# A change to a kernel

A Trainium2 kernel in raw Bass. Each change is traced through the code before it is run; then its result is given, and at the end why.

## The inputs

From the reference program:

~~~python
kernel_name = 'mk_cond_resid_d2_seqx_r4_93dc9a'
~~~

The reference program's inputs, by name, type and shape:

~~~text
x: float32 [16, 256, 256]
cond_256: float32 [16, 64]
mask_SxS_bk1: bool [256, 256]
L0_cond_Wq: float32 [256, 256]
L0_cond_Wk: float32 [256, 256]
L0_cond_Wv: float32 [256, 256]
L0_cond_Wo: float32 [256, 256]
L0_cond_g1w: float32 [256, 64]
L0_cond_g1b: float32 [256]
L0_cond_b1w: float32 [256, 64]
L0_cond_b1b: float32 [256]
L0_cond_g2w: float32 [256, 64]
L0_cond_g2b: float32 [256]
L0_cond_b2w: float32 [256, 64]
L0_cond_b2b: float32 [256]
L0_cond_gate_w: float32 [1024, 256]
L0_cond_hid_w: float32 [1024, 256]
L0_cond_out_w: float32 [256, 1024]
L1_cond_Wq: float32 [256, 256]
L1_cond_Wk: float32 [256, 256]
L1_cond_Wv: float32 [256, 256]
L1_cond_Wo: float32 [256, 256]
L1_cond_rms_scale: float32 [256]
L1_cond_Wc: float32 [512, 64]
L1_cond_bc: float32 [512]
~~~

## The kernel

This version passes the check below. Parts that the changes do not touch are left out, as marked.

~~~python
from contextlib import ExitStack
import concourse.bass as bass
from concourse import mybir
F32 = mybir.dt.float32
F32R = mybir.dt.float32r
BF16 = mybir.dt.bfloat16
I32 = mybir.dt.int32
U8 = mybir.dt.uint8
ACT = mybir.ActivationFunctionType
ALU = mybir.AluOpType
AX_X = mybir.AxisListType.X
P = 128
B = 16
T = 256
D = 256
H = 16
DH = D // H
HID = 1024
FC = D // P
TC = T // P
HC = HID // P
DT = 64
EPS = 1e-6
SCORE_SCALE = DH ** -0.5
PARTS = 6 * DH
MASKED = PARTS + 1
ROWS = MASKED + 3
# ... lines 28 to 30 left out
VW = 32
NEG = -1.0e38
VAR_TOP = 3.0e38
# ... lines 34 to 37 left out
FIRST, LAST = -3, 2 * B + 1
SPARE = B + 3
C_G1, C_B1, C_G2, C_B2, C_SHIFT, C_SCALE = 0, 2, 4, 6, 8, 10
CCH = 12
def stages(s):
    def layer(n):
        return None if n < 0 or n >= 2 * B else n // B
    at = {"N": s + 3, "A": s + 2, "V": s + 1, "B1": s + 1, "B2": s, "C": s - 1}
    found = {k: layer(n) for k, n in at.items()}
    found["C2"] = 0 if layer(s - 2) == 0 else None
    found["C3"] = 0 if layer(s - 3) == 0 else None
    found["R"] = 1 if layer(s - 2) == 1 else None
# ... lines 50 to 59 stand in the diff
        if g == 0 and L["A"] == 1:
            uses.append("Q")
        if g == 1 and L["C"] is not None:
            uses += ["T1a", "T1b"]
        if g == 1 and L["B2"] is not None:
            uses.append("sh1")
        if g == 1 and L["A"] == 0:
            uses.append("Q")
        if g == 2 and L["C"] is not None:
            uses.append("T2")
        if g == 3 and L["C"] is not None:
# ... lines 71 to 92 stand in the diff
    USES_BEFORE[_s + 1] = tuple(n + len(u) for n, u in zip(USES_BEFORE[_s], turns_of(_s)))
class Step:
    def __init__(self, s0, turn=None, full=True):
        self.s0, self.turn, self.full = s0, turn, full
        self.par = s0 % 2
        self.L = stages(s0)
        self.s = s0 if turn is None else turn * 2 + s0
    def n(self, ahead):
        return self.s + ahead
    def last(self):
        return Step(self.s0 - 1, self.turn, self.full)
    def bank(self, use):
        in_turn, small = turns_of(self.s0)
        spare = use in small
        at, banks = (small, 1) if spare else (in_turn, 2)
        k = USES_BEFORE[self.s0][spare] + at.index(use)
        before = k // banks
        if self.turn is not None:
            per = (USES_BEFORE[self.s0 + 2][spare] - USES_BEFORE[self.s0][spare]) // banks
            before = self.turn * per + before
        if spare:
            return 2, before
        return k % 2, before
# ... lines 116 to 119 left out
def after(eng, sem, count):
    if isinstance(count, int) and count <= 0:
        return
    eng.wait_ge(sem, count)
def run_steps(eng, step, short=None):
# ... lines 125 to 131 left out
    def layer_1(full):
# ... lines 133 to 137 left out
        for s in range(29, LAST + 1):
            step(Step(s, full=full))
    if short is None:
        layer_1(True)
    else:
        with eng.If(short() == 1):
# ... lines 144 to 150 stand in the diff
            return ctx.enter_context(nc.sbuf_tensor(name, shape, dt))
        def pb(name):
            return ctx.enter_context(nc.psum_tensor(name, [P, 512], F32))
        def sem(name):
            return ctx.enter_context(nc.semaphore(name))
        X = sb("X", [P, B, FC, T], F32)
# ... lines 157 to 167 left out
        nrm = sb("nrm", [P, FC, T], F32)
        xnh = [sb(f"xnh{i}", [P, FC, T], F32R) for i in range(2)]
        xnl = [sb(f"xnl{i}", [P, FC, T], F32R) for i in range(2)]
        dg = sb("dg", [P, 4, P], F32)
        crm = sb("crm", [P, FC, T], F32)
# ... lines 173 to 178 left out
        on = sb("on", [P, TC, H, DH], F32)
# ... lines 180 to 188 left out
        ident = sb("ident", [P, P], F32)
        identb = sb("identb", [P, P], BF16)
        ones = sb("ones", [P, P], F32)
        mean1 = sb("mean1", [P, 1], F32)
        cond = sb("cond", [P, CCH, B], F32)
# ... lines 194 to 199 stand in the diff
        nparts = sb("nparts", [P, TC, 3, 8], BF16)
        rows = sb("rows", [P, T], BF16)
        nT = rows[0:24, :]
        mask_row = rows[32:33, :]
        rsum = sb("rsum", [P, TC, H], F32)
# ... lines 205 to 212 left out
        s1ps = [pb(f"s1ps{i}") for i in range(2)]
        s2ps = [pb(f"s2ps{i}") for i in range(2)]
# ... lines 215 to 220 stand in the diff
        small_loaded = sem("small_loaded")
        raw_hi = sem("raw_hi")
# ... lines 223 to 227 left out
        stack_ones = sem("stack_ones")
# ... lines 229 to 232 left out
        cond_ready = sem("cond_ready")
# ... lines 234 to 238 left out
        sq_n = sem("sq_n")
        sq_c = sem("sq_c")
        z_ready = sem("z_ready")
# ... lines 242 to 248 stand in the diff
        c_affine = sem("c_affine")
        c_hi = sem("c_hi")
# ... lines 251 to 267 left out
        RAW = [
# ... lines 269 to 279 left out
        def flat(ap):
            return ap.rearrange("p a b -> p (a b)")
        block = ctx.enter_context(nc.Block())
        @block.sync
        def _(sp):
            def load_x(n):
                sp.dma_start(X[:, bass.ds(n, 1), :, :].rearrange("p o c t -> p (o c) t"),
                             xT[:, :, bass.ds(n * T, T)].rearrange("c p t -> p c t")).then_inc(x_loaded, 16)
            def load_raw(i):
                src = RAW[i][0]
                if i >= 2:
# ... lines 291 to 296 stand in the diff
            for i, buf in enumerate((y, rest, crm)):
                sp.dma_start(flat(buf[0:DT, :, :]), cond_w[:, 512 * i:512 * (i + 1)]).then_inc(small_loaded, 16)
            load_raw(0)
            for i, src in enumerate((mask, maskT)):
                sp.dma_start(hf[:, i, 0:P].bitcast(I32).rearrange("p (c t) -> p c t", c=TC), src)\
# ... lines 302 to 304 left out
            def write_parts(par, row, parts, written):
                for c in range(FC):
                    dst = bass.AP(scr[par].tensor, (6 * DH * c + row) * 8 * T,
                                  [[T, P], [DH * 8 * T, 3], [1, T]])
                    sp.dma_start(dst, parts[:, :, c, :]).then_inc(written, 16)
            def read_stack(par, half_):
                row = 0
                for parts in (3, 2, 1):
                    k = DH * parts
                    src = bass.AP(scr[par].tensor, half_ * 6 * DH * 8 * T,
                                  [[8 * T, k], [(6 * DH - k) * 8 * T, 2], [1, 8 * T]])
                    dst = stack[par][row:row + k, :, 8 * half_:8 * half_ + 8, :]
                    sp.dma_start(dst.rearrange("r o h t -> r o (h t)"), src).then_inc(stack_loaded[half_], 16)
# ... lines 318 to 322 left out
            def mask_row_in(st, half_):
                if st.s0 in (BRANCH - 1, BRANCH):
                    sp.wait_ge(mask_row_ready, 1)
                    sp.dma_start(kst[st.par][PARTS:MASKED, 8 * half_:8 * half_ + 8, :],
                                 mask_row[:, None, :].to_broadcast([1, 8, T])).then_inc(mask_row_loaded[half_], 16)
            def step(st):
                L, par = st.L, st.par
                registers = []
                def held(count):
                    if isinstance(count, int):
                        return count
                    registers.append(nc.sync.alloc_register(f"held{st.s0}_{len(registers)}"))
                    nc.sync.reg_mov(registers[-1], count)
# ... lines 336 to 341 stand in the diff
                heads_used = [held(UNITS * n_b2 + 8), held(UNITS * n_b2 + 16)]
                rows_used = [held(UNITS * n_b2), held(UNITS * (n_b2 - 1))]
# ... lines 344 to 348 left out
                result_made = held(st.n(-2 - B) + 1)
                def rows_in(half_):
                    after(sp, s2_full, rows_used[half_])
                    after(sp, *rows_made[half_])
# ... lines 353 to 358 stand in the diff
                        after(sp, swap_lo, m)
                        if m == 0:
                            sp.wait_ge(n_lo, B)
                            sp.wait_ge(n_hi, B)
                        sp.dma_start(nrm[:, :, :], w1[m].rearrange("(c p) n -> p c n", p=P)).then_inc(swap_loaded, 16)
                if L["N"] == 0 and st.s0 > FIRST:
                    after(sp, x_loaded, x_before)
                    load_x(n_x)
                if st.s0 == FIRST + 1:
                    load_raw(3)
# ... lines 369 to 374 stand in the diff
                    after(sp, q_low, a_split)
                    write_parts(par, 0, qp, q_written)
                    after(sp, k_low, a_split)
                    write_parts(par, 3 * DH, kp, k_written)
                    after(sp, q_written, a_written)
                    after(sp, k_written, a_written)
                    if L["B2"] is not None:
                        after(sp, s2_full, heads_used[0])
# ... lines 383 to 392 stand in the diff
                    mask_row_in(st, 1)
                    read_stack(par, 1)
# ... lines 395 to 397 left out
            sp.wait_ge(out_stored, 16 * B)
        @block.tensor
        def _(pe):
            mm = nc.tensor.matmul
# ... lines 402 to 407 left out
            for c in range(CCH):
                src = (y, rest, crm)[c // 4][0:DT, :, :].rearrange("p a b -> p (a b)")
                last = mm(acc[:, B * c:B * (c + 1)], src[:, P * (c % 4):P * (c % 4 + 1)],
                          cT[:, 0 if c < 8 else 1, :], start=True, stop=True)
            last.then_inc(cond_mm, 1)
            def open_bank(st, use):
                b, k = st.bank(use)
                after(pe, work_free[b], k)
                return work[b], work_full[b]
            def project_T(out, w, xh, xl, chunks=FC):
                for m in range(FC):
                    for c in range(chunks):
                        last = mm3(out[:, m * T:(m + 1) * T], Wh[:, w, c, P * m:P * (m + 1)],
# ... lines 421 to 511 left out
            def divide_in(st):
                after(pe, oT_ready, 2 * st.n(-1) + 2)
                for qh, use in enumerate(("T1a", "T1b")):
                    bank, full = open_bank(st, use)
                    for j in range(4):
                        last = nc.tensor.transpose(bank[:, P * j:P * (j + 1)], oT[:, j, P * qh:P * (qh + 1)],
                                                   ident[:, :])
                    last.then_inc(full, 1)
            def divide_out(st):
# ... lines 521 to 524 left out
                bank, full = open_bank(st, "T2")
                for m in range(FC):
                    for qh in range(TC):
                        src = on[:, qh, 8 * m:8 * m + 8, :].rearrange("p h d -> p (h d)")
                        last = nc.tensor.transpose(bank[:, T * m + P * qh:T * m + P * (qh + 1)], src,
                                                   ident[:, :])
                last.then_inc(full, 1)
            def value_projection(st):
# ... lines 533 to 535 left out
                bank, full = open_bank(st, "V")
                for t in range(TC):
                    for c in range(FC):
                        last = mm3(bank[:, D * t:D * (t + 1)], xnh[par][:, c, P * t:P * (t + 1)],
                                   xnl[par][:, c, P * t:P * (t + 1)], Wh[:, 2, c, :], Wl[:, 2, c, :],
                                   c == 0, c == FC - 1)
                last.then_inc(full, 1)
            def output_projection(st):
                b, k = st.bank("T2")
                after(pe, work_free[b], k + 1)
                bank, full = open_bank(st, "Wo")
                project_T(bank, 3, oh, ol).then_inc(full, 1)
            def qk_projection(st, use, w):
                after(pe, n_lo, st.n(2) + 1)
                bank, full = open_bank(st, use)
# ... lines 551 to 574 stand in the diff
                out = bank[0:24, 0:P].bitcast(BF16)
                for qh in range(TC):
                    last = nc.tensor.transpose(out[:, P * qh:P * (qh + 1)],
                                               nparts[:, qh, :, :].rearrange("p r h -> p (r h)"), identb[:, :])
                last.then_inc(full, 1)
            def count_hidden():
                pe.wait_ge(counts_in, 1)
                pe.wait_ge(cond_ready, 2)
                for qh in range(TC):
                    last = mm(acc[:, 0:T], ones[:, :], th[:, qh, :], start=qh == 0, stop=qh == TC - 1)
                last.then_inc(counts_ready, 1)
# ... lines 586 to 589 left out
            def step(st):
# ... lines 591 to 596 left out
                if st.s0 == 0:
                    pe.wait_ge(stack_ones, 6)
# ... lines 599 to 602 left out
                if st.s0 == SPARE:
                    pe.wait_ge(x1_ready, B)
                for g in range(SLOTS):
                    if L["C"] is not None:
                        if g == 1:
# ... lines 608 to 614 stand in the diff
                            shift_transpose(st, 0)
                    if g == 0 and L["A"] == 1:
                        query_projection(st)
                    if g == 0 and L["C"] is not None:
# ... lines 619 to 629 left out
                    if g == 3 and L["C"] is not None:
                        if st.s0 - 1 == B:
                            pe.wait_ge(swap_lo, 4)
                        output_projection(st)
                    if g == 1 and L["A"] == 0:
# ... lines 635 to 642 stand in the diff
                        value_projection(st)
                    if L["C2"] is not None:
                        swiglu_up(st, g)
                        if g >= 2:
# ... lines 647 to 657 stand in the diff
            run_steps(nc.tensor, step, short)
        @block.vector
        def _(dve):
            v = nc.vector
            def raw_low(i):
                _, hi, lo = RAW[i]
                dve.wait_ge(raw_loaded[i % 2], 16 * (i // 2 + 1))
                dve.wait_ge(raw_hi, i + 1)
                v.tensor_tensor(lo, flat(raw[i % 2]), hi.bitcast(F32), ALU.subtract).then_inc(raw_lo, 1)
            dve.wait_ge(cond_tanh, 1)
            v.tensor_scalar(cth[:, :], cth[:, :], 0.5, 0.5, ALU.mult, ALU.add).then_inc(setup, 1)
            dve.wait_ge(setup, 1)
            v.tensor_tensor(cT[:, 1, :], cth[:, :], cT[:, 0, :], ALU.mult).then_inc(cond_silu, 1)
            raw_low(0)
            def conditioning():
                dve.wait_ge(cond_mm, 1)
                v.tensor_tensor(cond[:, :, :], acc[:, 0:CCH * B].rearrange("p (c b) -> p c b", c=CCH),
                                cb[:, :][:, :, None].to_broadcast([P, CCH, B]), ALU.add).then_inc(setup, 1)
                dve.wait_ge(setup, 2)
                for c in range(FC):
                    v.tensor_scalar(cond[:, C_SCALE + c, :], cond[:, C_SCALE + c, :], 1.0,
                                    rs[:, c:c + 1], ALU.add, ALU.mult).then_inc(cond_ready, 1)
            def masks_and_path():
                dve.wait_ge(mask_loaded, 32)
                raw_mask, raw_maskT = (hf[:, i, 0:P].bitcast(U8).rearrange("p (c t) -> p c t", c=TC) for i in range(2))
                v.tensor_scalar(th[:, :, :], raw_mask, 1.0, None, ALU.mult).then_inc(counts_in, 1)
                v.tensor_scalar(msk[:, :, :], raw_mask, NEG, None, ALU.mult).then_inc(masks_ready, 1)
                v.tensor_scalar(mskT[:, :, :], raw_maskT, NEG, None, ALU.mult).then_inc(masks_ready, 1)
# ... lines 686 to 720 left out
            def opened(st, use):
                b, k = st.bank(use)
                after(dve, work_full[b], k + 1)
                return work[b], work_free[b]
            def divide(st):
                for qh, use in enumerate(("T1a", "T1b")):
                    bank, free = opened(st, use)
# ... lines 728 to 730 left out
                    v.tensor_tensor(on[:, qh, :, :], heads[:, :, 0:DH],
                                    rsum[:, qh, :][:, :, None].to_broadcast([P, H, DH]), ALU.mult)\
                     .then_inc(free, 1)
            def o_split(st):
                bank, free = opened(st, "T2")
                after(dve, o_high, st.n(-1) + 1)
                v.tensor_tensor(flat(ol[:, :, :]), bank[:, :], flat(oh[:, :, :]).bitcast(F32), ALU.subtract)\
                 .then_inc(free, 1)
            def qk_split(st, use, parts, hi_at, high):
                n = st.n(2)
                bank, free = opened(st, use)
                after(dve, high, n + 1)
                after(dve, k_low if use == "Q" else q_low, n if use == "Q" else n + 1)
                v.tensor_tensor(flat(rest[:, :, :]), bank[:, :],
                                parts[:, hi_at, :, :].rearrange("p c t -> p (c t)"), ALU.subtract).then_inc(free, 1)
            def attention_residual(st):
                n = st.n(-1)
                bank, free = opened(st, "Wo")
                after(dve, z_ready, n)
# ... lines 750 to 773 stand in the diff
                after(dve, tanh_ready, HC * n + i + 1)
                v.scalar_tensor_tensor(th[:, i % 2, :], th[:, i % 2, :], 1.0, bank[:, 0:T],
                                       ALU.add, ALU.mult).then_inc(silu_ready, 1)
                after(dve, silu_ready, HC * n + i + 1)
                after(dve, h_low, HC * n + i - 1)
                v.scalar_tensor_tensor(hf[:, i % 2, :], th[:, i % 2, :], 0.5, bank[:, T:2 * T],
                                       ALU.mult, ALU.mult).then_inc(free, 1)
            def step(st):
# ... lines 782 to 784 left out
                for g in range(SLOTS):
                    if g == 1 and L["C"] is not None:
                        divide(st)
                    if g == 2:
                        if L["C3"] is not None:
                            n = st.n(-3)
                            after(dve, down_done, HC * (n + 1))
                            x_n = X[:, bass.ds(n, 1), :, :].rearrange("p o c t -> p (o c t)")
                            v.tensor_tensor(x_n, acc[:, :], x_n, ALU.add).then_inc(x1_ready, 1)
                        if L["C"] is not None:
# ... lines 795 to 810 stand in the diff
                        maxima(st, g)
                        if g in (3, 7):
                            clamp_maxima(st, g // 4)
                    if g == 1 and L["A"] == 0:
                        qk_split(st, "Q", qp, 0, q_high)
                    if g == 3 and L["C"] == 0:
# ... lines 817 to 824 stand in the diff
                    if m is not None:
                        dve.wait_ge(swap_hi, m + 1)
                        v.tensor_tensor(Wl[:, m, :, :], nrm[:, :, :], Wh[:, m, :, :].bitcast(F32),
# ... lines 828 to 839 left out
        def _(act):
            a = nc.scalar
            def raw_high(i):
                act.wait_ge(raw_loaded[i % 2], 16 * (i // 2 + 1))
                a.copy(RAW[i][1], flat(raw[i % 2])).then_inc(raw_hi, 1)
            act.wait_ge(small_loaded, 16 * 6)
            a.activation(cth[:, :], cT[:, 0, :], ACT.Tanh, scale=0.5).then_inc(cond_tanh, 1)
            raw_high(0)
            def opened(st, use):
                b, k = st.bank(use)
                after(act, work_full[b], k + 1)
                return work[b], work_free[b]
            def exps(st, g):
                n = st.n(0)
                short = st.L["B2"] == 1 and not st.full
                for kh in key_halves(st.L["B2"], st.full):
# ... lines 856 to 861 left out
                    a.activation(E[:, exp_slot(st.L["B2"], st.full, g, kh), :], s2ps[g % 2 if short else u % 2][:, :], ACT.Exp,
                                 scale=SCORE_SCALE).then_inc(exp_done, 2 if short else 1)
# ... lines 864 to 872 left out
            def tanh(st, i):
# ... lines 874 to 877 left out
                a.activation(th[:, i % 2, :], bank[:, 0:T], ACT.Tanh, scale=0.5).then_inc(tanh_ready, 1)
# ... lines 879 to 883 left out
            def affine(st, buf, gain, shift, b, done, count):
                for c in range(FC):
                    a.activation(buf[:, c, :], buf[:, c, :], ACT.Identity,
                                 scale=cond[:, gain + c, bass.ds(b, 1)],
                                 bias=cond[:, shift + c, bass.ds(b, 1)]).then_inc(done, 1)
                after(act, done, count)
            def shift_store(st, half_):
                bank, free = opened(st, f"sh{half_}")
                after(act, shift_loaded[1 - half_], 48 * (st.n(0) + half_))
                a.copy(nT, bank[0:24, 0:P].bitcast(BF16)).then_inc(free, 1)
# ... lines 894 to 897 left out
            def middle(st, use, parts, mid):
                b, k = st.bank(use)
                after(act, work_free[b], k + 1)
# ... lines 901 to 908 stand in the diff
                    if g == 0 and L["C3"] is not None:
                        h_high_part(st.last(), st.n(-3), HC - 1)
                    if g == 2 and L["C"] is not None:
                        bank, _ = opened(st, "T2")
                        a.copy(flat(oh[:, :, :]), bank[:, :]).then_inc(o_high, 1)
# ... lines 914 to 920 left out
                    if g == 6 and st.s0 >= SPARE:
                        if L["B1"] is not None:
# ... lines 923 to 930 stand in the diff
                        exps(st, g)
                        if g == 1:
                            shift_store(st, 1)
                    if g == 5 and st.s0 < SPARE:
# ... lines 935 to 940 left out
                    if g == q_slot(L, 1):
                        bank, _ = opened(st, "K")
                        after(act, k_written, 32 * st.n(2))
# ... lines 944 to 957 stand in the diff
                    if g == 3 and L["V"] is not None:
                        bank, free = opened(st, "V")
# ... lines 960 to 965 stand in the diff
                        a.copy(xnh[1 - st.par][:, :, :],
                               X[:, bass.ds(n - B, 1), :, :].rearrange("p o c t -> p (o c) t")).then_inc(n_hi, 1)
                    if L["C2"] is not None:
                        tanh(st, g)
                        if g >= 1:
# ... lines 971 to 978 stand in the diff
                    if m is not None:
                        act.wait_ge(swap_loaded, 16 * (m + 1))
                        b, k = st.bank(("K", "K", "V", "Wo")[m])
                        act.wait_ge(work_full[b], k + 1)
                        a.copy(Wh[:, m, :, :], nrm[:, :, :]).then_inc(swap_hi, 1)
# ... lines 984 to 994 left out
        def _(pool):
            p = nc.gpsimd
            p.memset(ident[:, :], 0.0).then_inc(consts, 1)
# ... lines 998 to 1001 left out
            for i in range(2):
                last = p.memset(vaug[i][:, :, :, DH:VW], 0.0)
            last.then_inc(consts, 1)
# ... lines 1005 to 1008 left out
            p.tensor_copy(identb[:, :], ident[:, :]).then_inc(consts, 1)
            for i in range(2):
                last = p.memset(vaug[i][:, :, :, DH:DH + 1], 1.0)
            last.then_inc(consts, 1)
            def xb(n):
                return X[:, bass.ds(n, 1), :, :].rearrange("p o c t -> p (o c) t")
            def stack_constants(i):
                p.memset(kst[i][PARTS:ROWS, :, :].bitcast(F32), ONE_PAIR).then_inc(stack_ones, 1)
                p.memset(qst[i][PARTS:MASKED, :, :].bitcast(F32), ONE_PAIR).then_inc(stack_ones, 1)
                pool.wait_ge(stack_ones, 3 * i + 1)
                p.memset(kst[i][PARTS:MASKED, :, :].bitcast(F32), 0.0).then_inc(stack_ones, 1)
# ... lines 1020 to 1024 left out
            def shift_split(st, half_):
# ... lines 1026 to 1034 left out
                p.tensor_tensor(nparts[:, :, 0, :], nm, one, ALU.mult).then_inc(shift_order, 1)
# ... lines 1036 to 1038 left out
                p.tensor_tensor(nparts[:, :, 1, :], nrest[:, :, :], one, ALU.mult).then_inc(shift_order, 1)
                after(pool, shift_order, done + 3)
# ... lines 1041 to 1068 stand in the diff
                        n = st.n(-2)
                        after(pool, c_affine, 2 * (n + 1))
                        p.tensor_tensor(crm[:, :, :], crm[:, :, :], xb(n - B), ALU.add).then_inc(out_ready, 1)
# ... lines 1072 to 1080 stand in the diff
                        shift_split(st, 0)
                    if g == 4 and L["N"] == 1:
                        n = st.n(3)
                        after(pool, n_hi, n + 1)
                        if L["V"] is not None:
                            b, k = st.bank("V")
# ... lines 1087 to 1093 stand in the diff
                            n = st.n(-1)
                            p.tensor_tensor(xb(n), xb(n), y[:, :, :], ALU.add).then_inc(z_ready, 1)
                    if g == 7 and L["C"] == 0:
# ... lines 1097 to 1102 left out
                    shift_split(st, 1)
                if L["N"] == 0:
# ... lines 1105 to 1110 stand in the diff
                p.tensor_tensor(hl[:, i % 2, :], hf[:, i % 2, :], hh[:, i % 2, :].bitcast(F32),
                                ALU.subtract).then_inc(h_low, 1)
            run_steps(nc.gpsimd, step)
def kernel(**inputs):
# ... lines 1115 to 1120 left out
    def by_dim(name):
        return t(name).reshape(D, FC, H // FC, DH).transpose(0, 1, 3, 2).reshape(D, D)
    def chunks(vec):
        return vec.reshape(-1, P).T
    def words(m):
# ... lines 1126 to 1131 stand in the diff
        "w1": np.stack([by_dim("L1_cond_Wq"), by_dim("L1_cond_Wk"), t("L1_cond_Wv"), t("L1_cond_Wo")]),
        "condT": t("cond_256"),
        "cond_w": np.concatenate([t("L0_cond_g1w"), t("L0_cond_b1w"), t("L0_cond_g2w"), t("L0_cond_b2w"),
# ... lines 1135 to 1143 left out
    args = [nc.dram_tensor(k, v.shape, mybir.dt.from_np(v.dtype), kind="ExternalInput").ap()
            for k, v in arrays.items()]
    args.append(nc.dram_tensor("yT", (FC, P, B * T), F32, kind="ExternalOutput").ap())
# ... lines 1147 to 1150 left out
~~~

## The check

Each version is built for the chip and then run in the instruction-level simulator with its race detector on. The run must end, and the outputs must be finite and agree with the reference within bounds. A version can fail by a data race, a semaphore race, a deadlock, NaN or inf, wrong values, a read of memory that it has not written, or a refusal by the build. The simulator fills memory that was never written with NaN and refuses most reads of bytes that still belong to an earlier tile.

## Change 1, to the kernel above

~~~diff
--- before.py
+++ after.py
@@ -50,10 +50,12 @@
     return found
 def q_slot(L, later=0):
     return None if L["A"] is None else 1 - L["A"] + later
-def ms_slot(L):
+def norm_slot(L):
     if L["N"] == 0 or L["C"] == 0:
-        return 5
+        return 4
     return None if L["C"] is None else 6
+def norm_columns(L):
+    return 0 if L["N"] == 0 else 2, 4 if L["C"] is not None else 2
 def bank_uses(L):
     uses = []
     for g in range(SLOTS):
@@ -71,22 +73,18 @@
             uses.append("Wo")
         if g == q_slot(L, 1):
             uses.append("K")
-        if g == 1 and L["R"] is not None:
-            uses.append("bcR")
         if g == 3 and L["V"] is not None:
             uses.append("V")
-        if g == ms_slot(L):
+        if g == norm_slot(L) and L["C"] is not None:
             uses.append("ms")
         if g == 5 and L["B1"] is not None:
             uses.append("sh0")
         if L["C2"] is not None:
             uses.append(f"F{g}")
-        if g == 6:
-            uses += ["bcC"] * (L["C"] == 0) + ["bcN"] * (L["N"] == 0)
     return uses
 def turns_of(s):
     uses = bank_uses(stages(s))
-    small = [u for u in uses if s >= SPARE and u in ("sh0", "sh1", "bcR")]
+    small = [u for u in uses if s >= SPARE and u in ("sh0", "sh1")]
     return [u for u in uses if u not in small], small
 USES_BEFORE = {FIRST: (0, 0)}
 for _s in range(FIRST, LAST + 1):
@@ -144,7 +142,7 @@
             layer_1(False)
         with eng.Else():
             layer_1(True)
-def build(nc, xT, w0, w_ffn, w_out, w1, condT, cond_w, cond_b, rms_scale, mask, maskT, yT):
+def build(nc, xT, x_rows, w0, w_ffn, w_out, w1, condT, cond_w, cond_b, rms_scale, mask, maskT, yT):
     ctx = ExitStack()
     with ctx:
         def sb(name, shape, dt):
@@ -194,6 +192,7 @@
         var = sb("var", [P, 4], F32)
         power = sb("power", [P, 4], F32)
         rstd = sb("rstd", [P, 4], F32)
+        sums = sb("sums", [P, TC], F32)
         nmax = sb("nmax", [P, 2, TC, 8], F32)
         units = sb("units", [P, 8], F32)
         nrest = sb("nrest", [P, TC, 8], F32)
@@ -215,6 +214,7 @@
         pvps = pb("pvps")
         acc = pb("acc")
         work = [pb("work0"), pb("work1"), acc]
+        r_scr = nc.dram_tensor("r_scr", (P, 4), F32, kind="Internal").ap()
         scr = [nc.dram_tensor(f"scr{i}", (2, 6 * DH, 8 * T), BF16, kind="Internal").ap() for i in range(2)]
         x_loaded = sem("x_loaded")
         raw_loaded = [sem(f"raw_loaded{i}") for i in range(2)]
@@ -242,7 +242,10 @@
         work_full = [sem(f"work_full{i}") for i in range(3)]
         work_free = [sem(f"work_free{i}") for i in range(3)]
         rstd_ready = sem("rstd_ready")
-        diag_ready = sem("diag_ready")
+        rows_loaded, sums_ready = sem("rows_loaded"), sem("sums_ready")
+        var_ready = sem("var_ready")
+        rstd_written, rstd_spread = sem("rstd_written"), sem("rstd_spread")
+        n_normed, c_normed = sem("n_normed"), sem("c_normed")
         n_affine = sem("n_affine")
         n_hi = sem("n_hi")
         n_lo = sem("n_lo")
@@ -291,6 +294,9 @@
                     after(sp, raw_lo, i - 1)
                 sp.dma_start(raw[i % 2].rearrange("p a b -> p (a b)").rearrange(
                     "p (c n) -> p c n", c=src.shape[1]), src).then_inc(raw_loaded[i % 2], 16)
+            def load_rows(n):
+                sp.dma_start(flat(nrm[:, :, :]), x_rows[:, bass.ds(n * TC * D, TC * D)]).then_inc(rows_loaded, 16)
+            load_rows(0)
             load_x(0)
             for dst, s in ((cT[:, 0, :], condT), (cb[:, :], cond_b), (rs[:, :], rms_scale)):
                 sp.dma_start(dst, s).then_inc(small_loaded, 16)
@@ -336,6 +342,8 @@
                     return nc.sync.snap(registers[-1], min_val=0, max_val=1 << 20)
                 n_x, n_a, n_b1, n_b2 = st.n(3), st.n(2), st.n(1), st.n(0)
                 x_before = held(16 * n_x)
+                split_before = held(n_x)
+                spread_before, roots_made, roots_written = held(16 * n_x), held(n_x + 1), held(16 * (n_x + 1))
                 scratch_read = held(48 * (n_a - 1))
                 a_split = held(n_a + 1)
                 a_written = held(32 * (n_a + 1))
@@ -353,6 +361,15 @@
                     for r in range(3):
                         sp.dma_start(qst[par if half_ else 1 - par][MASKED + r:MASKED + r + 1, 8 * half_:8 * half_ + 8, :],
                                      rows[8 * r:8 * r + 8, :]).then_inc(shift_loaded[half_], 16)
+                def spread_roots():
+                    c0, c1 = norm_columns(L)
+                    after(sp, rstd_spread, spread_before)
+                    after(sp, rstd_ready, roots_made)
+                    k = c1 - c0
+                    sp.dma_start(bass.AP(r_scr.tensor, 0, [[k, P], [1, k]]), rstd[:, c0:c1]).then_inc(rstd_written, 16)
+                    after(sp, rstd_written, roots_written)
+                    sp.dma_start(flat(dg[:, c0:c1, :]),
+                                 bass.AP(r_scr.tensor, 0, [[0, P], [1, k * P]])).then_inc(rstd_spread, 16)
                 def load_swap(slot):
                     m = SWAPS.get((st.s0, slot))
                     if m is not None:
@@ -369,6 +386,9 @@
                 load_swap(4)
                 if L["B2"] is not None:
                     rows_in(1)
+                if L["N"] == 0 and st.s0 > FIRST:
+                    after(sp, n_lo, split_before)
+                    load_rows(n_x)
                 if L["A"] is not None:
                     for half_ in range(2):
                         after(sp, stack_loaded[half_], scratch_read)
@@ -383,10 +403,14 @@
                     mask_row_in(st, 0)
                     read_stack(par, 0)
                 load_swap(6)
+                if norm_slot(L) == 4:
+                    spread_roots()
                 if L["R"] is not None:
                     store_result(st.n(-2 - B), result_made)
                 if L["B1"] is not None:
                     rows_in(0)
+                if norm_slot(L) == 6:
+                    spread_roots()
                 if L["A"] is not None:
                     if L["B2"] is not None:
                         after(sp, s2_full, heads_used[1])
@@ -551,24 +575,13 @@
                 project_T(bank, w, xnh[st.par], xnl[st.par]).then_inc(full, 1)
             def mean_squares(st):
                 bank, full = open_bank(st, "ms")
-                jobs = []
-                if st.L["N"] == 0:
-                    after(pe, sq_n, st.n(3) + 1)
-                    jobs.append((nrm[:, :, :], 0))
-                if st.L["C"] is not None:
-                    after(pe, sq_c, st.n(-1) + 1)
-                    jobs.append((dg[:, :, :].rearrange("p (c u) t -> p c (u t)", c=FC), 2))
-                for src, col in jobs:
-                    for t in range(TC):
-                        for c in range(FC):
-                            last = mm(bank[:, col + t:col + t + 1], src[:, c, P * t:P * (t + 1)],
-                                      mean1[:, :], start=c == 0, stop=c == FC - 1, skip_group_check=True)
+                after(pe, sq_c, st.n(-1) + 1)
+                src = dg[:, :, :].rearrange("p (c u) t -> p c (u t)", c=FC)
+                for t in range(TC):
+                    for c in range(FC):
+                        last = mm(bank[:, t:t + 1], src[:, c, P * t:P * (t + 1)],
+                                  mean1[:, :], start=c == 0, stop=c == FC - 1, skip_group_check=True)
                 last.then_inc(full, 1)
-            def broadcast_rstd(st, use, col):
-                bank, full = open_bank(st, use)
-                after(pe, diag_ready, st.n(2 if use == "bcR" else 3) + 1)
-                mm(bank[:, 0:T], ones[:, :], dg[:, col:col + 2, :].rearrange("p a b -> p (a b)"),
-                   start=True, stop=True).then_inc(full, 1)
             def shift_transpose(st, half_):
                 bank, full = open_bank(st, f"sh{half_}")
                 after(pe, shift_parts, 2 * st.n(1 - half_) + half_ + 1)
@@ -608,7 +621,7 @@
                             divide_in(st)
                         if g == 2:
                             divide_out(st)
-                    if g == ms_slot(L):
+                    if g == norm_slot(L) and L["C"] is not None:
                         mean_squares(st)
                     if g == 5:
                         if L["B1"] is not None and st.s0 < SPARE:
@@ -635,8 +648,6 @@
                         query_projection(st)
                     if g == q_slot(L, 1):
                         qk_projection(st, "K", 1)
-                    if g == 1 and L["R"] is not None:
-                        broadcast_rstd(st, "bcR", 2)
                     if g == 3 and L["V"] is not None:
                         if st.s0 + 1 == B:
                             pe.wait_ge(swap_lo, 3)
@@ -647,11 +658,6 @@
                             swiglu_down(st.n(-2), g - 2)
                     if g < 2 and L["C3"] is not None:
                         swiglu_down(st.n(-3), HC - 2 + g)
-                    if g == 6:
-                        if L["C"] == 0:
-                            broadcast_rstd(st, "bcC", 2)
-                        if L["N"] == 0:
-                            broadcast_rstd(st, "bcN", 0)
             def short():
                 pe.wait_ge(flag_ready, 1)
                 return nc.tensor.value_load(short_flag[0:1, 0:1], min_val=0, max_val=1)
@@ -750,24 +756,30 @@
                 v.tensor_tensor(flat(y[:, :, :]), bank[:, :],
                                 X[:, bass.ds(n, 1), :, :].rearrange("p o c t -> p (o c t)"), ALU.add)\
                  .then_inc(free, 1)
-            def rsqrt(st):
-                lo = 0 if st.L["N"] == 0 else 2
-                hi = 4 if st.L["C"] is not None else 2
-                c = slice(lo, hi)
-                bank, free = opened(st, "ms")
-                v.tensor_scalar(var[:, c], bank[:, c], EPS, VAR_TOP, ALU.add, ALU.min).then_inc(free, 1)
-            def diagonals(st):
-                lo = 0 if st.L["N"] == 0 else 2
-                hi = 4 if st.L["C"] is not None else 2
-                c = slice(lo, hi)
-                after(dve, rstd_ready, st.n(3) + 1)
-                v.tensor_tensor(dg[:, c, :], ident[:, :][:, None, :].to_broadcast([P, hi - lo, P]),
-                                rstd[:, c][:, :, None].to_broadcast([P, hi - lo, P]), ALU.mult)\
-                 .then_inc(diag_ready, 1)
-            def normalize(st, use, dst, src):
-                bank, free = opened(st, use)
-                v.tensor_tensor(dst, src, bank[:, 0:T][:, None, :].to_broadcast([P, FC, T]), ALU.mult)\
-                 .then_inc(free, 1)
+            def variances(st):
+                if st.L["N"] == 0:
+                    n = st.n(3)
+                    after(dve, sq_n, n + 1)
+                    v.tensor_reduce(sums[:, :], nrm[:, :, :], AX_X, ALU.add).then_inc(sums_ready, 1)
+                    after(dve, sums_ready, n + 1)
+                    v.tensor_scalar(var[:, 0:2], sums[:, :], EPS, VAR_TOP, ALU.add, ALU.min).then_inc(var_ready, 1)
+                if st.L["C"] is not None:
+                    bank, free = opened(st, "ms")
+                    v.tensor_scalar(var[:, 2:4], bank[:, 0:2], EPS, VAR_TOP, ALU.add, ALU.min).then_inc(free, 1)
+            def spread(made, col):
+                c0, c1 = norm_columns(made.L)
+                after(dve, rstd_spread, 16 * (made.n(3) + 1))
+                by_row = flat(dg[:, c0:c1, :]).rearrange("q (p c) -> q c p", c=c1 - c0)
+                return by_row[:, col - c0:col - c0 + 2, :][:, None, :, :].to_broadcast([P, FC, TC, P])
+            def halves(buf):
+                return buf.rearrange("p c (t q) -> p c t q", t=TC)
+            def normalize_c(made):
+                v.tensor_tensor(halves(crm[:, :, :]), halves(y[:, :, :]), spread(made, 2), ALU.mult).then_inc(c_normed, 1)
+            def normalize_n(st):
+                after(dve, x_loaded, 16 * (st.n(3) + 1))
+                v.tensor_tensor(halves(nrm[:, :, :]),
+                                X[:, bass.ds(st.n(3), 1), :, :].rearrange("p o c (t q) -> p (o c) t q", t=TC),
+                                spread(st, 0), ALU.mult).then_inc(n_normed, 1)
             def swiglu(st, i):
                 n = st.n(-2)
                 bank, free = opened(st, f"F{i}")
@@ -795,16 +807,14 @@
                             o_split(st)
                         if L["R"] is not None:
                             after(dve, out_stored, 16 * (st.n(-2) - B))
-                            normalize(st, "bcR", crm[:, :, :], y[:, :, :])
-                    if g == ms_slot(L):
-                        rsqrt(st)
+                            normalize_c(st.last())
+                    if g == norm_slot(L):
+                        variances(st)
                     if g == 7:
                         if L["C"] == 0:
-                            normalize(st, "bcC", crm[:, :, :], y[:, :, :])
+                            normalize_c(st)
                         if L["N"] == 0:
-                            n = st.n(3)
-                            normalize(st, "bcN", nrm[:, :, :],
-                                      X[:, bass.ds(n, 1), :, :].rearrange("p o c t -> p (o c) t"))
+                            normalize_n(st)
                     if g == 0 and L["A"] == 1:
                         qk_split(st, "Q", qp, 0, q_high)
                     if L["B1"] is not None:
@@ -817,8 +827,6 @@
                         attention_residual(st)
                     if g == q_slot(L, 1):
                         qk_split(st, "K", kp, 2, k_high)
-                    if (g == 7 and L["C"] == 1) or (g == 6 and (L["N"] == 0 or L["C"] == 0)):
-                        diagonals(st)
                     if L["C2"] is not None:
                         swiglu(st, g)
                     m = SWAPS.get((st.s0, g))
@@ -901,8 +909,6 @@
                 a.copy(parts[:, 1, :, :], rest[:, :, :]).then_inc(mid, 1)
             def step(st):
                 L = st.L
-                if st.s0 == FIRST:
-                    act.wait_ge(cond_ready, 2)
                 if st.s0 == 0:
                     act.wait_ge(raw_lo, 4)
                 for g in range(SLOTS):
@@ -923,8 +929,7 @@
                             shift_store(st, 0)
                     if g == 7 and L["C"] == 0:
                         n = st.n(-1)
-                        b, k = st.bank("bcC")
-                        after(act, work_free[b], k + 1)
+                        after(act, c_normed, n + 1)
                         affine(st, crm, C_G2, C_B2, n, c_affine, 2 * (n + 1))
                         a.copy(xch[1 - st.par][:, :, :], crm[:, :, :]).then_inc(c_hi, 1)
                     if L["B2"] is not None:
@@ -944,14 +949,12 @@
                         a.copy(kp[:, 2, :, :].rearrange("p c t -> p (c t)"), bank[:, :]).then_inc(k_high, 1)
                     if g == 2 and L["R"] is not None:
                         n = st.n(-2)
-                        b, k = st.bank("bcR")
-                        after(act, work_free[b], k + 1)
+                        after(act, c_normed, n + 1)
                         affine(st, crm, C_SCALE, C_SHIFT, n - B, c_affine, 2 * (n + 1))
                     if g == 3 and L["C"] == 1:
                         bank, free = opened(st, "Wo")
                         if L["R"] is not None:
-                            b, k = st.bank("bcR")
-                            after(act, work_free[b], k + 1)
+                            after(act, c_normed, st.n(-2) + 1)
                         else:
                             act.wait_ge(z_ready, B)
                         a.copy(flat(y[:, :, :]), bank[:, :]).then_inc(free, 1)
@@ -960,6 +963,10 @@
                         after(act, pv_done, 2 * st.n(0))
                         a.copy(vaug[1 - st.par][:, :, :, 0:DH],
                                bank[:, :].rearrange("p (t h d) -> p t h d", t=TC, h=H)).then_inc(free, 1)
+                    if g == 3 and L["N"] == 0:
+                        n = st.n(3)
+                        after(act, rows_loaded, 16 * (n + 1))
+                        a.activation(nrm[:, :, :], nrm[:, :, :], ACT.Square, scale=D ** -0.5).then_inc(sq_n, 1)
                     if g == 4 and L["N"] == 1:
                         n = st.n(3)
                         after(act, x1_ready, n - B + 1)
@@ -971,8 +978,9 @@
                             h_high_part(st, st.n(-2), g - 1)
                     if g == 7 and L["N"] == 0:
                         n = st.n(3)
-                        b, k = st.bank("bcN")
-                        after(act, work_free[b], k + 1)
+                        if st.s0 == FIRST:
+                            act.wait_ge(cond_ready, 2)
+                        after(act, n_normed, n + 1)
                         affine(st, nrm, C_G1, C_B1, n, n_affine, 2 * (n + 1))
                         a.copy(xnh[1 - st.par][:, :, :], nrm[:, :, :]).then_inc(n_hi, 1)
                     m = SWAPS.get((st.s0, g))
@@ -1041,28 +1049,21 @@
                 p.tensor_tensor(nparts[:, :, 2, :], nrest[:, :, :], nparts[:, :, 1, :],
                                 ALU.subtract).then_inc(shift_parts, 1)
             def inverse_roots(st):
-                c = slice(0 if st.L["N"] == 0 else 2, 4 if st.L["C"] is not None else 2)
-                b, k = st.bank("ms")
-                after(pool, work_free[b], k + 1)
+                c = slice(*norm_columns(st.L))
+                if st.L["N"] == 0:
+                    after(pool, var_ready, st.n(3) + 1)
+                if st.L["C"] is not None:
+                    b, k = st.bank("ms")
+                    after(pool, work_free[b], k + 1)
+                after(pool, rstd_written, 16 * st.n(3))
                 p.tensor_tensor(rstd[:, c], var[:, c], power[:, c], ALU.pow).then_inc(rstd_ready, 1)
             def step(st):
                 L = st.L
                 for g in range(SLOTS):
                     if g == 0 and L["C3"] is not None:
                         h_low_part(st.n(-3), HC - 1)
-                    if g == 3 and st.s0 == FIRST:
-                        pool.wait_ge(sq_n, 1)
-                        for i in range(2):
-                            stack_constants(i)
-                        pool.wait_ge(stack_ones, 6)
                     if g == q_slot(L):
                         low_q(st, qp, 0, 2, q_mid, q_low)
-                    if g == 2:
-                        if L["N"] == 0:
-                            n = st.n(3)
-                            after(pool, x_loaded, 16 * (n + 1))
-                            after(pool, n_lo, n)
-                            p.tensor_tensor(nrm[:, :, :], xb(n), xb(n), ALU.mult).then_inc(sq_n, 1)
                     if g == q_slot(L, 1):
                         low_q(st, kp, 2, 0, k_mid, k_low)
                     if g == 2 and L["R"] is not None:
@@ -1072,9 +1073,7 @@
                     if g == 3 and L["C"] is not None:
                         b, k = st.bank("Wo")
                         after(pool, work_free[b], k + 1)
-                        b, k = st.bank("bcR") if L["R"] is not None else \
-                            st.last().bank("bcN" if st.last().L["N"] == 0 else "bcC")
-                        after(pool, work_full[b], k + 1)
+                        after(pool, c_normed, st.n(-1))
                         p.tensor_tensor(dg[:, :, :].rearrange("p (c u) t -> p c (u t)", c=FC),
                                         y[:, :, :], y[:, :, :], ALU.mult).then_inc(sq_c, 1)
                     if g == 4 and L["B1"] is not None:
@@ -1087,7 +1086,7 @@
                             after(pool, work_full[b], k + 1)
                         p.tensor_tensor(xnl[1 - st.par][:, :, :], xb(n - B),
                                         xnh[1 - st.par][:, :, :].bitcast(F32), ALU.subtract).then_inc(n_lo, 1)
-                    if g == ms_slot(L):
+                    if g == norm_slot(L):
                         inverse_roots(st)
                     if g == 5:
                         if L["C"] == 0:
@@ -1105,6 +1104,10 @@
                     after(pool, n_hi, st.n(3) + 1)
                     p.tensor_tensor(xnl[1 - st.par][:, :, :], nrm[:, :, :],
                                     xnh[1 - st.par][:, :, :].bitcast(F32), ALU.subtract).then_inc(n_lo, 1)
+                if st.s0 == FIRST:
+                    for i in range(2):
+                        stack_constants(i)
+                    pool.wait_ge(stack_ones, 6)
             def h_low_part(n, i):
                 after(pool, h_high, HC * n + i + 1)
                 after(pool, down_done, HC * n + i - 1)
@@ -1126,6 +1129,7 @@
         return np.ascontiguousarray(m).view(np.int32).reshape(TC, P, T // 4).transpose(1, 0, 2)
     arrays = {
         "xT": a["x"].transpose(2, 0, 1).reshape(FC, P, B * T),
+        "x_rows": a["x"].reshape(B, TC, P, D).transpose(2, 0, 1, 3).reshape(P, B * TC * D),
         "w0": np.stack([by_dim("L0_cond_Wq"), by_dim("L0_cond_Wk"), t("L0_cond_Wv"), t("L0_cond_Wo")]),
         "w_ffn": np.stack([t("L0_cond_gate_w"), t("L0_cond_hid_w")]),
         "w_out": t("L0_cond_out_w"),
~~~

### Trace

1. The hunks, in order.
- `ms_slot` becomes `norm_slot` (5 becomes 4); new `norm_columns`.
- Bank uses `bcR`, `bcC`, `bcN` go; `ms` needs `L["C"]`.
- New input `x_rows`, tile `sums`, DRAM `r_scr` (P, 4); semaphores `rows_loaded`, `sums_ready`, `var_ready`, `rstd_written`, `rstd_spread`, `n_normed`, `c_normed` replace `diag_ready`.
- SP: `load_rows` writes `nrm`; three held counts; `spread_roots` copies `rstd` to `r_scr` to `dg`.
- PE: `mean_squares` reads only `dg`; `broadcast_rstd` goes.
- DVE: `variances`, `spread`, `normalize_c`, `normalize_n`.
- ACT: new waits, Square on `nrm`, `cond_ready` wait moved.
- Pool: new waits, `stack_constants` moved.
- Host: `x_rows`.

2. Stage ranges. N=0 holds for s=-3..12, C=0 for s=1..16, C=1 for s=17..32, R for s=18..33. So `norm_slot` is 4 for s=-3..16, 6 for 17..32, None for 33. Exactly one `inverse_roots` and one `spread_roots` run per step from -3 to 32, and step s is number s+4. That matches `rstd_ready >= n_x + 1`, `rstd_written >= 16*(n_x+1)` and `rstd_spread >= 16*(made.n(3)+1)`: 1, 16, 16 at s=-3; 36, 576, 576 at s=32. For R at s=18, `st.last()` gives 16*21 with columns (2,4), the spread of step 17.

3. Bank parity in looped steps. `per` divides the uses of two steps by 2. Both steps of a pair share their stage pattern, so each loses the same uses and the in-turn sum stays even. The spare list has divisor 1. The loop bounds are left out.

4. Values. `x_rows` puts token t*128+p on partition p, with 512 floats per batch, equal to `flat(nrm)` (FC*T = 512). Square with scale D^-0.5 gives x²/D, and the reduce over the last 256 gives `sums[p, t]`, the mean square. `r_scr` holds index p*k+c. The zero-step source repeats that row to all partitions, and the Trainium skill, "DMA: Bandwidth & Descriptors", allows a source to repeat. `"q (p c) -> q c p"` undoes the index, and `halves` pairs column t, token p with t*128+p. For k=4 the write is 512 floats, all of `dg`; for k=2 it is 256. The layout agrees.

5. `nrm`, per step. `load_rows(n)` follows `n_lo >= n`, the Pool read of the previous contents, which follows `n_hi`. Square waits for `rows_loaded`, the reduce for `sq_n`. `normalize_n` overwrites `nrm` after `rstd_spread`, which chains back through `rstd_ready`, `var_ready` and `sums_ready` to the reduce. `load_rows(n+1)` is issued only after `n_lo`, hence after load n completed, so `rows_loaded` has one transfer in flight. Swap loads into `nrm` start after `n_lo >= B`, beyond the last rows load.

6. `sums`, `var`, `rstd`, `r_scr` reuse. The next reduce follows `sq_n`, which follows `n_lo` of the earlier step, which follows that step's `var` write and Pool `pow`. `var[:, 2:4]` at step s follows `ms` full, then `sq_c`, a later Pool instruction behind `c_normed`. `rstd` is rewritten after `rstd_written >= 16*n`. `r_scr` is rewritten after `rstd_spread >= 16*n_x`. These are chained by printed waits.

7. Can the spread overwrite `dg` while it is read? With C, the spread follows `rstd_ready`, then `work_free` of `ms`, then the matmuls that read the squares. For s=-2..0 (columns 0:2, no C) the earlier reader is `normalize_n(s-1)`, and SP has already waited on `n_lo >= n_x` before `load_rows`. That wait orders it.

8. Can Pool's squares overwrite `dg` while it is read? At g==3 the write covers all of `dg`, and the old wait on `bcN`/`bcC`/`bcR` is replaced by `after(pool, c_normed, st.n(-1))`. `normalize_c` runs once per step for s=1..16 and s=18..33, so after step s≤16 the count is s. At step s in 2..17 the wait is s-1, the `normalize_c` of step s-1. At s=18 it is 17, the g==2 normalize of that step, and at s=32 it is 31. ACT's waits agree: `n+1` = s at g==7, `n(-2)+1` = s-1 for R.

9. The other reader, `normalize_n(s-1)`, comes after `normalize_c` on DVE and is not covered by `c_normed`. At s=1 the count is 0 and no wait is emitted at all. However, Pool ends step s-1 with `after(pool, n_hi, st.n(3) + 1)` under `L["N"] == 0`. `n_hi` follows `affine`, which follows `n_normed`. Pool also waits on `work_free` of `Wo`, a later DVE instruction. The overwrite is ordered for s=1..13. At s=1 the spread of step 0 has landed by the same chain. At s=17 the spread of step 16 precedes `normalize_c`, and at s=18 that of step 17 precedes count 17.

10. Deadlock through SP order? Slot-4 `spread_roots` stands after `read_stack(par, 0)`, which needs `q_low`, `k_low` (slots 0 to 2) and `s2_full >= UNITS*n_b2 + 8`, half of PE's step. `load_rows` is issued before these, so the g==3 Square is fed. SP then waits for `rstd_ready` from Pool g==4, which needs DVE g==4, `ms` at PE g==4 and `sq_c` from Pool g==3. `rows_in(0)` and `read_stack(par, 1)` now stand behind it; the printed counts tie them to the next step or to the end of this one. DVE blocks at g==7 on the spread, whose SP predecessors need earlier slots only. For slot 6, the spread follows `rows_in(0)`, made at ACT g==6 (g==5 at s=17 and 18) from Pool's g==4 split, and `store_result`, from Pool g==2. Its consumer is DVE g==2 of the next step. `rows_in(1)` before `load_rows` needs ACT g==1 and not the Square. The definitions of `rows_made` and the PE score loop are left out. No printed wait points forward to a later slot.

11. Removed waits. `x_loaded` moves to `normalize_n`, the first printed reader of X[n]. `load_x(n)` waits `x_before`, so one load is in flight, but step -3 has no SP load and step -2 issues load 1 after 16. DVE's wait for 16*(n+1) is then exact. `cond_ready` now precedes ACT's first `affine`, ACT's first printed read of `cond`. `ms` at PE g==4 is freed by DVE alone, and the bank turns come from the shared `bank_uses`. The order within g==4, `ms` before `F4`, is the same on PE and DVE. `stack_constants` keeps its own waits, and PE waits for `stack_ones >= 6` at s=0.

12. `y` and `crm`. `normalize_c` at g==7 reads `y`, written by DVE at g==3; `rstd_spread` chains through `sq_c` to that bank's free. The `crm` readers of the previous step have their waits partly left out. Pool's `xcl` work at g==7 of step s-1 precedes `rstd_ready` of step s on the same queue, as it preceded `bcC`. At startup `load_rows(0)` writes `nrm`, while `cond_w` uses `y`, `rest` and `crm`.

13. Build limits. `sums` adds 8 bytes per partition, and six semaphores net are small against the 256 on the core, of which some are reserved. The DVE operands have partition plus three free dims, all starting at partition 0, and the PSUM read has one input. SP gains three held registers per looped step; the register budget and release lines are left out, and the Trainium skill does not say. The `rstd` store has runs of 8 or 16 bytes, 128 descriptors.

14. Forecast. No printed line leaves a race, a miscount or a cycle. The riskiest new access is Pool's write of squares into `dg` after `normalize_n`, closed by the end-of-step `after(pool, n_hi, st.n(3) + 1)`. The remaining risks are, in order, an ordering that rests on same-queue position alone (`crm`, `var[:, 2:4]`), a cycle through the hidden SP waits, and register exhaustion. The version is expected to pass.

Verdict before the run: it passes the check (chance of passing: 66 in 100).

### Result

The version failed with a data race.

~~~text
RaceCondition: Serialization hazard (Pool instruction with Q7 core 6 writing SBUF partitions 96-111 then Pool instruction with Q7 core 0 writing SBUF partitions 96-111): the earlier instruction is Pool instruction #18 and engine Pool is only synchronized with Pool instructions through #17 when the current instruction issues; two Q7 cores both reading, or both writing, the same 16 SBUF partitions at the same time can corrupt data and hang the Pool engine (seen on trn2 hardware). Make the Pool engine wait for the earlier instruction's completion before it issues the current one.
Earlier instruction:
I-14389 :  PL TensorTensor wait:S[n_hi]>=1 out=[dt.float32r@xnl0_set:[[512, 128], [1, 512]]] in=[dt.float32@nrm_set:[[512, 128], [1, 512]], dt.float32@xnh0_set:[[512, 128], [1, 512]]] op=AluOpType.subtract  update:S[n_lo]++1
Current instruction:
I-14390 :  PL Memset out=[dt.float32@stack0_set+395264:[[4096, 4], [1, 2048]]] mode=Const constant=1065369472  update:S[stack_ones]++1
~~~

## Trying a fix

The message is whole. Its earlier instruction, Pool #18 (I-14389), is the first end-of-step subtract: it writes `xnl0` from `nrm` and `xnh0` over 128 partitions, so core 6 serves 96-111, and it raises `n_lo` to 1. The current one (I-14390) is the first memset of `stack_constants(0)`, `kst[i][PARTS:ROWS, :, :]`. PARTS is 6 * 16 = 96 and ROWS is 100; cores are counted from the operand's start, so core 0 serves 96-111. Pool is synchronized only through #17. The change removed `pool.wait_ge(sq_n, 1)`, then the completion wait for Pool's own squares, and moved the memsets directly behind the subtract, with no wait between them. A repair here can wait for that subtract: `n_lo` of 1 there. Only the first wait is missing; `pool.wait_ge(stack_ones, 6)` still separates the memsets from the next step. No other printed Pool operand begins off partition 0.

~~~diff
--- before.py
+++ after.py
@@ -1106,4 +1106,5 @@
                                     xnh[1 - st.par][:, :, :].bitcast(F32), ALU.subtract).then_inc(n_lo, 1)
                 if st.s0 == FIRST:
+                    pool.wait_ge(n_lo, 1)
                     for i in range(2):
                         stack_constants(i)
~~~

At step -3, `st.n(3)` is 0, so the subtract is the first increment of `n_lo` and the wait for 1 covers exactly #18. It is already issued and needs only `n_hi`, so no cycle arises; the next `n_lo` increment is a later Pool instruction. No space is added. The main risk is a second fault hidden by this early stop: the register budget, SP order through left-out waits, or reuse of `dg` and `crm` in later steps. Chance of passing: 77 in 100.

The patched version passed the check.

The run confirms that the wait on `n_lo` removes the reported fault and that no second one follows in the simulator; the patched version was not run on a chip. It cures the fault and keeps the whole change, giving up only the overlap of the subtract with the first memset. "No other printed Pool operand begins off partition 0" is false: the `qst` and second `kst` memsets in `stack_constants` also begin at `PARTS`, which is 96. Core 0 serves partitions 96-111 in each of these printed memsets, so this hazard does not arise between them.

## Why change 1 failed

Two Q7 cores must not both read, or both write, the same 16 partitions at once, even in different tensors; that rule comes from the message. The Trainium skill, "GPSIMD Engine Reference", states that consecutive Pool instructions are no barrier between cores. Before the change, the wait on `sq_n` in front of the memsets protected them. The message reports corruption and hangs seen on trn2; the failing version was not run on a chip.

The trace in hindsight. Step 11 closed the move with "`stack_constants` keeps its own waits". That holds for the waits inside the function, but not for the one that stood in front of it. The step looked only at the consumer, PE's `stack_ones >= 6`, and never at the new neighbour on Pool, which the diff prints. Asking why Pool waited on its own squares, which share no bytes with `kst`, would have exposed an ordering between Q7 cores.

The "three held registers" of step 13, "three held counts" in step 1, should be four: `split_before`, `spread_before`, `roots_made` and `roots_written`. Step 14's "No printed line leaves a race, a miscount or a cycle" falls with step 11. The risks that step 14 names, `crm`, `var[:, 2:4]`, the hidden SP waits and the registers, lie in lines that the patched version leaves as they were, and it passed.

To carry over. When a block of Pool instructions moves, list the waits left behind, including waits on Pool's own semaphores, and look at the new predecessor. Count the cores from each operand's start partition. Where two Pool compute instructions would have different cores both read, or both write, the same 16 partitions, the later one needs a wait that covers the earlier one's completion, or an explicit drain between them, even when the tensors differ. Here that is a memset starting at partition 96 after a 128-partition write.
